# A change to a kernel

A Trainium2 kernel in raw Bass. Each change is traced through the code before it is run; then its result is given, and at the end why.

## The inputs

From the reference program:

~~~python
kernel_name = 'mk_seq_preln_d2_jaxref_r8_29e18d'
~~~

The reference program's inputs, by name, type and shape:

~~~text
L0_attn_x: float32 [8, 512, 128]
L0_attn_Wd_q_w: float32 [128, 64]
L0_attn_Wd_q_b: float32 [64]
L0_attn_Wu_q_w: float32 [64, 128]
L0_attn_Wu_q_b: float32 [128]
L0_attn_Wq_r_w: float32 [64, 128]
L0_attn_Wq_r_b: float32 [128]
L0_attn_Wk_r_w: float32 [128, 128]
L0_attn_Wk_r_b: float32 [128]
L0_attn_Wd_kv_w: float32 [128, 64]
L0_attn_Wd_kv_b: float32 [64]
L0_attn_Wu_k_w: float32 [64, 128]
L0_attn_Wu_k_b: float32 [128]
L0_attn_Wu_v_w: float32 [64, 128]
L0_attn_Wu_v_b: float32 [128]
L0_attn_Wo_w: float32 [128, 128]
L0_attn_Wo_b: float32 [128]
L0_ffn_gate_w: float32 [8, 128]
L0_ffn_gate_bias: float32 [8]
L0_ffn_w1: float32 [8, 128, 128]
L0_ffn_w3: float32 [8, 128, 128]
L0_ffn_w2: float32 [8, 128, 128]
L0_ffn_sw1: float32 [256, 128]
L0_ffn_sw3: float32 [256, 128]
L0_ffn_sw2: float32 [128, 256]
L1_attn_w_qkv: float32 [192, 128]
L1_attn_w_proj: float32 [128, 128]
L1_attn_q_gain: float32 [16]
L1_ffn_gate_w: float32 [6, 128]
L1_ffn_gate_b: float32 [6]
L1_ffn_ew1: float32 [6, 128, 128]
L1_ffn_ew2: float32 [6, 128, 128]
L1_ffn_ew3: float32 [6, 128, 128]
L1_ffn_fc1: float32 [128, 128]
L1_ffn_fc2: float32 [128, 128]
L1_ffn_fc3: float32 [128, 128]
~~~

## The kernel

This version passes the check below. Parts that the changes do not touch are left out, as marked.

~~~python
from contextlib import ExitStack
import numpy as np
import concourse.bass as bass
from concourse import mybir
F32 = mybir.dt.float32
F16 = mybir.dt.float16
BF16 = mybir.dt.bfloat16
I32 = mybir.dt.int32
ALU = mybir.AluOpType
ACT = mybir.ActivationFunctionType
AX = mybir.AxisListType.X
RMAX = bass.bass_isa.ReduceOp.max
P = 128
BATCH, SEQ = 8, 512
NT = SEQ // P
HEADS, HD = 16, 8
GROUPS = 4
GH = HEADS // GROUPS
KV1 = 4
VW = 32
VH = HD + 1
EXPERTS = (8, 6)
SHARED = (2, 1)
TOTAL = tuple(e + s for e, s in zip(EXPERTS, SHARED))
SCORE_SCALE = (1.0 / float(np.sqrt(np.float32(HEADS + 64 + 64))), 1.0 / float(np.sqrt(np.float32(HD))))
SAFE = 60.0
WS = 256.0
LN_EPS = 1e-5
RMS_EPS = float(np.finfo(np.float32).eps)
MAGIC = float(0x5F3759DF)
FAR = -1e30
ROUNDS = GROUPS * NT
LAG = dict(prepare=0, rounds=1, gather=2, experts=3)
PLAN = dict(
# ... lines 35 to 46 left out
    experts=({1: "x", 4: "x", 7: "x", 10: "x", 13: "x", 16: "x", 19: "x", 22: "x", 25: "x", 27: "x", 29: "x_last"},
             {1: "x", 5: "x", 9: "x", 13: "x", 17: "x", 21: "x", 25: "x", 28: "x_last"}))
USES = dict(f_out01="AB", f_out23="AB", f_turn="A", f_project="B", f_split="A", f_logits="B", x="AB", a_turn="B", a_latent="A",
            a_rope_k="AB", a_key="A", a_value="B", a_rope_q="AB", a_query="A", a_norms="AB", a_qkv="AB",
            a_transpose="AB", w_turn="A")
OB, AB, BB, YB = 4, 5, 6, 7
PLACES = ((0, 1, 2, 3), (0, 1, 4, 5))
def build(nc, t, out):
    ctx = ExitStack()
    with ctx:
        def sb(name, shape, dt=F32):
            return ctx.enter_context(nc.sbuf_tensor(name, shape, dt))
# ... lines 59 to 78 left out
        tern = sb("tern", [P, 5 * 64])
        up_hi = sb("up_hi", [P, sum(TOTAL) * 2 * P], F16)
        up_lo = sb("up_lo", [P, sum(TOTAL) * 2 * P], F16)
        down = sb("down", [P, sum(TOTAL) * P])
        gw_hi = sb("gw_hi", [P, 2 * 8], F16)
        gw_lo = sb("gw_lo", [P, 2 * 8], F16)
        x_in = sb("x_in", [P, NT, P])
        x_att = [sb(f"x_att{n}", [P, NT, P]) for n in range(2)]
        x_mix = [sb(f"x_mix{n}", [P, NT, P]) for n in range(2)]
        a_xn = sb("a_xn", [P, NT, P])
        xnT = sb("xnT", [P, SEQ])
# ... lines 90 to 117 left out
        a_mv = sb("a_mv", [P, NT, 2])
        a_s = sb("a_s", [P, 4, 80])
        o_s = sb("o_s", [P, 4, 8])
        f_st = sb("f_st", [P, NT, 6])
        f_mv = sb("f_mv", [P, NT, 2])
        f_s = sb("f_s", [P, 4, 8])
        f_xn = sb("f_xn", [P, NT, P])
        f_hi = [sb(f"f_hi{l}", [P, SEQ], F16) for l in range(2)]
        f_lo = [sb(f"f_lo{l}", [P, SEQ], F16) for l in range(2)]
        r = sb("r", [P, 8, 32])
        gate = [sb(f"gate{n}", [P, NT, 8]) for n in range(2)]
        work = sb("work", [P, 16, SEQ])
        th, u, v = work[:, 0:2, :], work[:, 2:4, :], work[:, 4:6, :]
        ps = ctx.enter_context(nc.psum_tensor("ps", [P, 8, 512], F32))
        NUP = sum(TOTAL) * 2 * P
        raw = work[:].rearrange("p a b -> p (a b)")
        up_raw, gw_raw = raw[:, 0:NUP], raw[:, 8 * SEQ + 3 * P:8 * SEQ + 3 * P + 16]
        tern_raw = raw[0:64, 9 * SEQ:9 * SEQ + 5 * P].rearrange("p (s n) -> p s n", n=P)
        tern_out = raw[0:64, 11 * SEQ:11 * SEQ + 5 * P]
        tb, td, tq = (raw[0:64, k * SEQ:(k + 1) * SEQ].bitcast(BF16)[:, 0:5 * P] for k in (13, 14, 15))
        tsc = raw[0:64, 10 * SEQ + 2 * P:10 * SEQ + 3 * P].bitcast(BF16)[:, 0:10]
        tsum, lim, neg = (raw[0:64, 12 * SEQ + k * P:12 * SEQ + k * P + 10] for k in (1, 2, 3))
        COUNTS = dict(
            weights=dict(weights_split=(1,), ternary_made=(1,)),
            rounds=dict(scores_full=(32, 32), probs_made=(32, 32), probs_masked=(0, 32), values_added=(16, 16),
                        heads_copied=(4, 4)),
            prepare=dict(x_loaded=(16, 16), att_normed=(1, 1), resid_kept=(1, 1), key_made=(1, 0), query_made=(1, 0), qk_made=(0, 1),
                         hi_made=(2, 2), squares_made=(2, 2), lo_made=(2, 0), keys_placed=(192, 192),
                         queries_placed=(192, 192), shift_cleared=(1, 1), heads_masked=(1, 1), bound_made=(1, 1),
                         bound_spread=(1, 1), flag_made=(1, 1), maxima_full=(65, 65), maxima_read=(65, 65)),
            gather=dict(mix_normed=(1, 1), mix_hi_made=(1, 1), router_exp=(1, 1)),
            experts=dict(tanh_made=TOTAL, down_full=TOTAL, down_read=TOTAL, x_stored=(16, 16)))
        STAGE_OF = {name: stage for stage, names in COUNTS.items() for name in names}
        sems = {n: ctx.enter_context(nc.semaphore(n)) for n in
                list(STAGE_OF) + ["A_full", "A_read", "B_full", "B_read", "dve_step", "pool_step"]}
        loaded = ctx.enter_context(nc.semaphore("loaded"))
        weights_loaded = ctx.enter_context(nc.semaphore("weights_loaded"))
        a_full, a_read, b_full, b_read = (sems[n] for n in ("A_full", "A_read", "B_full", "B_read"))
        consts = [(ident, "ident"), (w_ct, "w_ct"), (bcol, "bcol"), (w_k, "w_k"), (w_ckv, "w_ckv"), (w_q, "w_q"),
                  (cosT, "cosT"), (sinT, "sinT"), (bv_row, "bv_row"), (bo_row, "bo_row"), (smax[:, 0:P], "blocks"),
                  (headmask, "headmask"), (causal, "causal"), (ident16, "ident16"), (w_o, "w_o")]
        weights = [(up_raw, "w_up"), (gw_raw, "gw"), (tern_raw, "w_tern"), (down, "down"),
                   (gb_row, "gb_row"), (place, "place"), (gain_row, "gain_row"), (cos1, "cos1"), (sin1, "sin1")]
        with nc.Block() as block:
            @block.gpsimd
            def _(pool):
                nc.gpsimd.memset(vals[0][:], 1.0)
                nc.gpsimd.memset(vals[1][:], 1.0).then_inc(sems["pool_step"], 1)
                pool.wait_ge(sems["pool_step"], 1)
                nc.gpsimd.memset(k_st[96:128, :, :], 0.0)
        all_sems = sorted(s.num for s in sems.values())
        assert all_sems == list(range(all_sems[0], all_sems[-1] + 1))
        def clear_all():
            nc.gpsimd.sem_clear(range(all_sems[0], all_sems[-1] + 1))
            nc.all_engine_barrier()
        clear_all()
        def slot_of(n):
            slot = {stage: (n - lag) // BATCH if 0 <= n - lag < 2 * BATCH else None for stage, lag in LAG.items()}
            return {**slot, "weights": 0 if n == 1 else None}
        def up_w(w, layer, k, b):
            i = ((TOTAL[0] if layer else 0) + k) * 2 + b
            return w[:, i * P:(i + 1) * P]
        def tile(buf, i):
            return buf[:, i * P:(i + 1) * P]
        def pieces(slot):
            halves, experts = [], 0
            for half in range(2 * ROUNDS):
                now = []
                for stage in ("weights", "prepare", "gather", "experts"):
                    if slot[stage] is not None:
                        for name in PLAN[stage][slot[stage]].get(half, "").split():
                            now.append((name, experts if name == "x" else 0))
                            experts += name == "x"
                halves.append(now)
            assert slot["experts"] is None or experts == TOTAL[slot["experts"]]
            return halves
        def run(numbers, later):
            slots = [slot_of(n) for n in numbers]
            plan = [pieces(slot) for slot in slots]
            order = [(i, p) for i, halves in enumerate(plan) for half in halves for p in half]
            def part(i, stage):
                return (numbers[i] - LAG[stage]) % 2
            def rows(i, stage, of):
                n = (numbers[i] - LAG[stage]) % BATCH + later
                return of[bass.ds(n, 1)].rearrange("a (t p) d -> p (a t) d", p=P)
            def at(name, i, k=1):
                stage = STAGE_OF[name]
                per = COUNTS[stage][name]
                assert 1 <= k <= per[slots[i][stage]], (name, i, k)
                return sum(per[s[stage]] for s in slots[:i] if s[stage] is not None) + k
            def use(bank, i, name, k=0):
                n = 0
                for j, (what, kk) in order:
                    n += bank in USES.get(what, "")
                    if (j, what, kk) == (i, name, k):
                        return n
                raise AssertionError((bank, i, name, k))
            with nc.Block() as block:
                @block.sync
                def _(sp):
                    for i, s in enumerate(slots):
                        layer = s["prepare"]
                        if layer is not None:
                            places = PLACES[part(i, "prepare")]
                            if i:
                                sp.wait_ge(sems["att_normed"], at("att_normed", i - 1))
                                sp.wait_ge(sems["resid_kept"], at("resid_kept", i - 1))
                            sp.dma_start(x_in[:], rows(i, "prepare", out if layer else t["x"]))\
                                .then_inc(sems["x_loaded"], 16)
                        if numbers[i] == 0:
                            for tile_, name in consts:
                                sp.dma_start(tile_[:], t[name]).then_inc(loaded, 16)
                            for tile_, name in weights:
                                sp.dma_start(tile_[:], t[name]).then_inc(weights_loaded, 16)
                        if layer is not None:
                            sp.wait_ge(sems["hi_made"], at("hi_made", i, 1))
                            for p0 in (0, 32):
                                for g in range(GROUPS):
                                    sp.dma_start(k_st[p0:p0 + 32, g, :], khi[32 * g:32 * g + 32, :])\
                                        .then_inc(sems["keys_placed"], 16)
                            if layer:
                                sp.wait_ge(a_read, use("A", i, "a_transpose"))
                            else:
                                sp.wait_ge(sems["lo_made"], at("lo_made", i, 1))
                            for g in range(GROUPS):
                                sp.dma_start(k_st[64:96, g, :], klo[32 * g:32 * g + 32, :])\
                                    .then_inc(sems["keys_placed"], 16)
                            sp.wait_ge(sems["hi_made"], at("hi_made", i, 2))
                            if s["rounds"] is not None:
                                sp.wait_ge(sems["scores_full"], at("scores_full", i, 4 * NT))
                            for p0 in (0, 64):
                                for g in range(GROUPS):
                                    sp.dma_start(q_st[p0:p0 + 32, places[g], :], qhi[32 * g:32 * g + 32, :])\
                                        .then_inc(sems["queries_placed"], 16)
                            if layer:
                                sp.wait_ge(b_read, use("B", i, "a_transpose"))
                            else:
                                sp.wait_ge(sems["lo_made"], at("lo_made", i, 2))
                            for g in range(GROUPS):
                                sp.dma_start(q_st[32:64, places[g], :], qlo[32 * g:32 * g + 32, :])\
                                    .then_inc(sems["queries_placed"], 16)
                        if s["experts"] is not None:
                            sp.wait_ge(sems["down_read"], at("down_read", i, TOTAL[s["experts"]]))
                            sp.dma_start(rows(i, "experts", out), x_mix[part(i, "experts")][:]).then_inc(sems["x_stored"], 16)
                    ends = [i for i, s in enumerate(slots) if s["experts"] is not None]
                    if ends:
                        sp.wait_ge(sems["x_stored"], at("x_stored", ends[-1], 16))
                @block.gpsimd
                def _(pool):
                    def mask(i, j, half):
                        kb = j % NT
                        pool.wait_ge(sems["probs_made"], at("probs_made", i, 2 * j + half + 1))
                        d = prob[:, j % 3, 2 * half:2 * half + 2, kb * P:(kb + 1) * P]
                        nc.gpsimd.affine_select(out=d, in_=d, compare_op=ALU.is_ge, fill=0.0, base=0,
                                                pattern=[[0, 2], [1, P]], channel_multiplier=-1)\
                            .then_inc(sems["probs_masked"], 1)
                    def keep_residual(i, layer):
                        pool.wait_ge(sems["att_normed"], at("att_normed", i))
                        if slots[i]["gather"] is not None:
                            pool.wait_ge(b_read, use("B", i, "f_project"))
                        keep = x_att[part(i, "prepare")]
                        if layer == 0:
                            nc.gpsimd.tensor_tensor(keep[:], x_in[:], bo_row[:, None, :].to_broadcast([P, NT, P]),
                                                    ALU.add).then_inc(sems["resid_kept"], 1)
                        else:
                            nc.gpsimd.tensor_copy(keep[:], x_in[:]).then_inc(sems["resid_kept"], 1)
                    def clear_shift(i, layer):
                        pool.wait_ge(sems["resid_kept"], at("resid_kept", i))
                        if slots[i]["rounds"] == 1 and masked[0]:
                            pool.wait_ge(sems["probs_masked"], at("probs_masked", i, masked[0]))
                        if slots[i]["rounds"] is not None:
                            pool.wait_ge(sems["scores_full"], at("scores_full", i, 4 * NT))
                        nc.gpsimd.memset(q_st[96:128, 0:2, :], 0.0)
                        own = PLACES[part(i, "prepare")][2]
                        nc.gpsimd.memset(q_st[96:128, own:own + 2, :], 0.0).then_inc(sems["shift_cleared"], 1)
                        pool.wait_ge(sems["shift_cleared"], at("shift_cleared", i))
                    def spread_bound(i):
                        pool.wait_ge(sems["bound_made"], at("bound_made", i))
                        nc.gpsimd.partition_all_reduce(norms[:, 3:4], norms[:, 2:3], P, RMAX).then_inc(sems["bound_spread"], 1)
                    if numbers[0] == 0:
                        pool.wait_ge(loaded, 16 * len(consts))
                    for i, s in enumerate(slots):
                        masked = [0]
                        for half in range(2 * ROUNDS):
                            if s["rounds"] == 1:
                                mask(i, half // 2, half % 2)
                                masked[0] = half + 1
                            for name, k in plan[i][half]:
                                if name == "a_query" or name == "a_gain":
                                    clear_shift(i, s["prepare"])
                                elif name == ("a_latent" if s["prepare"] == 0 else "a_qkv"):
                                    keep_residual(i, s["prepare"])
                                elif name == "a_norms":
                                    spread_bound(i)
                @block.scalar
                def _(act):
                    A = nc.scalar.activation
                    def exponentials(i, layer, j, half):
                        q0 = (j % NT) * P if layer else 0
                        if j >= 3:
                            act.wait_ge(sems["values_added"], at("values_added", i, j - 2))
                        elif i and slots[i - 1]["rounds"] is not None:
                            act.wait_ge(sems["values_added"], at("values_added", i - 1, ROUNDS))
                        act.wait_ge(sems["scores_full"], at("scores_full", i, 2 * j + half + 1))
                        A(prob[:, j % 3, 2 * half:2 * half + 2, q0:SEQ], ps[:, 2 * half:2 * half + 2, q0:SEQ], ACT.Exp,
                          scale=SCORE_SCALE[layer]).then_inc(sems["probs_made"], 1)
                    def turn_norm(i):
                        act.wait_ge(b_full, use("B", i, "a_turn"))
                        A(xnT[:], ps[:, BB, :], ACT.Copy).then_inc(b_read, 1)
                    def latent(i):
                        act.wait_ge(a_full, use("A", i, "a_latent"))
                        A(ctT[:], ps[:, AB, :], ACT.Identity, bias=bcol[:, 0:1]).then_inc(a_read, 1)
                    def qkv(i):
                        for half, (bank, full, read) in enumerate(((AB, a_full, a_read), (BB, b_full, b_read))):
                            two = ps[:, bank, 0:384].rearrange("p (t n) -> p t n", n=192)
                            act.wait_ge(full, use("AB"[half], i, "a_qkv"))
                            A(qk[:, 2 * half:2 * half + 2, :], two[:, :, 0:160], ACT.Copy)
                            to = vals[part(i, "prepare")][:, 2 * half:2 * half + 2, 0:KV1 * VH]
                            A(to.rearrange("p t (k d) -> p t k d", d=VH)[:, :, :, 0:HD],
                              two[:, :, 160:192].rearrange("p t (k d) -> p t k d", d=HD), ACT.Copy).then_inc(read, 1)
                    def split(i, layer, n):
                        f, bank, hi, sq = ((kf, AB, khi, ksq), (qf, BB, qhi, qsq))[n]
                        if layer == 0:
                            made = ("key_made", "query_made")[n]
                            act.wait_ge(sems[made], at(made, i))
                            src = f[:]
                        else:
                            act.wait_ge((a_full, b_full)[n], use("AB"[n], i, "a_transpose"))
                            src = ps[:, bank, :]
                        A(hi[:], src, ACT.Copy).then_inc(sems["hi_made"], 1)
                        act.wait_ge(sems["hi_made"], at("hi_made", i, n + 1))
                        A(sq[:], hi[:], ACT.Square).then_inc(sems["squares_made"], 1)
                    def turn_out(i):
                        act.wait_ge(a_full, use("A", i, "f_turn"))
                        A(yT[:], ps[:, AB, :], ACT.Copy).then_inc(a_read, 1)
                    def mix_hi(i, layer):
                        act.wait_ge(a_full, use("A", i, "f_split"))
                        A(f_hi[part(i, "gather")][:], ps[:, AB, :], ACT.Copy).then_inc(sems["mix_hi_made"], 1)
                    def router_exp(i, layer):
                        n = NT * EXPERTS[layer]
                        act.wait_ge(b_read, use("B", i, "f_logits"))
                        A(r[:, 1, 0:n], r[:, 0, 0:n], ACT.Exp, scale=-1.0 if layer else 1.0 / WS)\
                            .then_inc(sems["router_exp"], 1)
                    def expert(i, layer, k):
                        act.wait_ge(a_full, use("A", i, "x", k))
                        if k >= 2:
                            act.wait_ge(a_read, use("A", i, "x", k - 2))
                        A(th[:, k % 2, :], ps[:, AB, :], ACT.Tanh, scale=0.5 / WS).then_inc(sems["tanh_made"], 1)
                    if numbers[0] == 0:
                        act.wait_ge(loaded, 16 * len(consts))
                    for i, s in enumerate(slots):
                        for j in range(2 * ROUNDS):
                            if s["rounds"] is not None:
                                exponentials(i, s["rounds"], j // 2, j % 2)
                            for name, k in plan[i][j]:
                                if name == "a_turn":
                                    turn_norm(i)
                                elif name == "a_latent":
                                    latent(i)
                                elif name == "a_qkv":
                                    qkv(i)
                                elif name in ("a_split_k", "a_split_q"):
                                    split(i, s["prepare"], 0 if name == "a_split_k" else 1)
                                elif name == "f_turn":
                                    turn_out(i)
                                elif name == "f_split":
                                    mix_hi(i, s["gather"])
                                elif name == "f_scores":
                                    router_exp(i, s["gather"])
                                elif name == "x":
                                    expert(i, s["experts"], k)
                @block.vector
                def _(dve):
                    done = [0]
                    def step(ins):
                        done[0] += 1
                        ins.then_inc(sems["dve_step"], 1)
                    def settle():
                        dve.wait_ge(sems["dve_step"], done[0])
                    def link(ins):
                        step(ins)
                        settle()
                    V = nc.vector
                    def rsqrt(val, y, tmp):
                        yi, vi = y.bitcast(I32), val.bitcast(I32)
                        link(V.tensor_scalar(yi, vi, 1, None, ALU.logical_shift_right))
                        link(V.tensor_scalar(yi, yi, -1.0, MAGIC, ALU.mult, ALU.add))
                        for _ in range(3):
                            link(V.scalar_tensor_tensor(tmp, y, -0.5, y, ALU.mult, ALU.mult))
                            link(V.tensor_tensor(tmp, tmp, val, ALU.mult))
                            link(V.scalar_tensor_tensor(y, tmp, 1.5, y, ALU.add, ALU.mult))
                    def norm_stats(src, st, mv, s):
                        for b in range(NT):
                            step(V.bn_stats(st[:, b, :], src[:, b, :]))
                        settle()
                        for b in range(NT):
                            step(V.bn_aggr(mv[:, b, :], st[:, b, :]))
                        settle()
                        link(V.tensor_scalar(s[:, 0, 0:NT], mv[:, :, 1], LN_EPS, None, ALU.add))
                    def norm_apply(src, dst, mv, s, name):
                        rsqrt(s[:, 0, 0:NT], s[:, 1, 0:NT], s[:, 2, 0:NT])
                        link(V.scalar_tensor_tensor(s[:, 3, 0:NT], mv[:, :, 0], -1.0, s[:, 1, 0:NT], ALU.mult, ALU.mult))
                        for b in range(NT):
                            last = V.tensor_scalar(dst[:, b, :], src[:, b, :], s[:, 1, b:b + 1], s[:, 3, b:b + 1],
                                                   ALU.mult, ALU.add)
                        last.then_inc(sems[name], 1)
                    def rope_parts(i, name, cols):
                        dve.wait_ge(a_full, use("A", i, name))
                        V.scalar_tensor_tensor(ropeA[:, 0:SEQ], ps[:, AB, :], bcol[:, cols[0]:cols[0] + 1], cosT[:],
                                               ALU.add, ALU.mult).then_inc(a_read, 1)
                        dve.wait_ge(b_full, use("B", i, name))
                        V.scalar_tensor_tensor(ropeB[:, 0:SEQ], ps[:, BB, :], bcol[:, cols[1]:cols[1] + 1], sinT[:],
                                               ALU.add, ALU.mult).then_inc(b_read, 1)
                        dve.wait_ge(b_read, use("B", i, name))
                    def rope_sum(i, name, col, dst, made):
                        dve.wait_ge(a_full, use("A", i, name))
                        V.scalar_tensor_tensor(ropeA[:, 0:SEQ], ps[:, AB, :], bcol[:, col:col + 1], ropeA[:, 0:SEQ],
                                               ALU.add, ALU.add).then_inc(a_read, 1)
                        dve.wait_ge(a_read, use("A", i, name))
                        V.tensor_tensor(dst[:], ropeA[:, 0:SEQ], ropeB[:, 0:SEQ], ALU.add).then_inc(sems[made], 1)
                        dve.wait_ge(sems[made], at(made, i))
                    def values0(i):
                        dve.wait_ge(b_full, use("B", i, "a_value"))
                        to = vals[part(i, "prepare")][:, :, 0:HEADS * VH].rearrange("p t (h d) -> p t h d", d=VH)
                        V.tensor_tensor(to[:, :, :, 0:HD], ps[:, BB, :].rearrange("p (t h d) -> p t h d", t=NT, d=HD),
                                        bv_row[:].rearrange("p (h d) -> p h d", d=HD)[:, None, :, :]
                                        .to_broadcast([P, NT, HEADS, HD]), ALU.add).then_inc(b_read, 1)
                    n1 = NT * 20
                    def square_heads(i):
                        dve.wait_ge(b_read, use("B", i, "a_qkv"))
                        flat = qk[:].rearrange("p t (h d) -> p (t h) d", d=HD)
                        sqv = ropeA[:].rearrange("p (h d) -> p h d", d=HD)
                        link(V.tensor_tensor(sqv, flat, flat, ALU.mult))
                        link(V.tensor_reduce(a_s[:, 0, 0:n1], sqv, AX, ALU.add))
                        link(V.tensor_scalar(a_s[:, 0, 0:n1], a_s[:, 0, 0:n1], 1.0 / HD, RMS_EPS, ALU.mult, ALU.add))
                    def rms_heads():
                        rsqrt(a_s[:, 0, 0:n1], a_s[:, 1, 0:n1], a_s[:, 2, 0:n1])
                        flat = qk[:].rearrange("p t (h d) -> p (t h) d", d=HD)
                        link(V.tensor_tensor(qn[:].rearrange("p t (h d) -> p (t h) d", d=HD), flat,
                                             a_s[:, 1, 0:n1][:, :, None].to_broadcast([P, n1, HD]), ALU.mult))
                    def rope1():
                        for b in range(NT):
                            q4 = qn[:, b, :].rearrange("p (h d) -> p h d", d=HD)
                            A_ = ropeA[:, b * 160:(b + 1) * 160].rearrange("p (h d) -> p h d", d=HD)
                            B_ = ropeB[:, b * 160:(b + 1) * 160].rearrange("p (h d) -> p h d", d=HD)
                            step(V.tensor_tensor(A_, q4, cos1[:, b, None, :].to_broadcast([P, 20, HD]), ALU.mult))
                            step(V.tensor_tensor(B_[:, :, 0:4], q4[:, :, 4:8],
                                                 sin1[:, b, None, 0:4].to_broadcast([P, 20, 4]), ALU.mult))
                            step(V.tensor_tensor(B_[:, :, 4:8], q4[:, :, 0:4],
                                                 sin1[:, b, None, 4:8].to_broadcast([P, 20, 4]), ALU.mult))
                        settle()
                    def finish1():
                        A_ = ropeA[:].rearrange("p (t n) -> p t n", n=160)
                        B_ = ropeB[:].rearrange("p (t n) -> p t n", n=160)
# ... lines 472 to 477 left out
                        V.tensor_copy(kf[:].rearrange("p (k g d) -> p k g d", g=GH, d=HD),
                                      ktok[:, :, None, :].to_broadcast([P, NT * KV1, GH, HD])).then_inc(sems["qk_made"], 1)
                    def low_part(i, layer, n):
                        f, bank, hi, lo = ((kf, AB, khi, klo), (qf, BB, qhi, qlo))[n]
                        dve.wait_ge(sems["hi_made"], at("hi_made", i, n + 1))
                        V.tensor_tensor(lo[:], ps[:, bank, :] if layer else f[:], hi[:], ALU.subtract)\
                            .then_inc((a_read, b_read)[n] if layer else sems["lo_made"], 1)
                    def guard_bound(i):
                        dve.wait_ge(a_full, use("A", i, "a_norms"))
                        V.tensor_reduce(norms[:, 0:1], ps[:, AB, :], AX, ALU.max).then_inc(a_read, 1)
                        dve.wait_ge(b_full, use("B", i, "a_norms"))
                        V.tensor_reduce(norms[:, 1:2], ps[:, BB, :], AX, ALU.max).then_inc(b_read, 1)
                        dve.wait_ge(b_read, use("B", i, "a_norms"))
                        V.tensor_tensor(norms[:, 2:3], norms[:, 0:1], norms[:, 1:2], ALU.mult).then_inc(sems["bound_made"], 1)
# ... lines 492 to 503 left out
                    def guard_flag(i, layer):
                        dve.wait_ge(sems["bound_spread"], at("bound_spread", i))
                        V.tensor_scalar(flag[:], norms[:, 3:4], (0.98 * SAFE / SCORE_SCALE[layer]) ** 2, None,
                                        ALU.is_le).then_inc(sems["flag_made"], 1)
# ... lines 508 to 539 left out
                    def copy_heads(i, layer, g):
                        dve.wait_ge(sems["values_added"], at("values_added", i, 4 * g + 4))
                        if g == 0 and slots[i]["gather"] is not None:
                            dve.wait_ge(b_full, use("B", i, "f_out23"))
                        V.tensor_copy(o_sb[:, g, :], ps[:, OB, :]).then_inc(sems["heads_copied"], 1)
                    def scale_out(i, b):
                        bank, full, read, c = ((AB, a_full, a_read, "A"), (BB, b_full, b_read, "B"))[b % 2]
                        dve.wait_ge(full, use(c, i, "f_out01" if b < 2 else "f_out23"))
                        o = ps[:, bank, :].rearrange("p (h w) -> p h w", w=VW)
                        link(V.reciprocal(rden[:, b, :], o[:, :, HD]))
                        V.tensor_tensor(y_tok[:, b, :].rearrange("p (h d) -> p h d", d=HD), o[:, :, 0:HD],
                                        rden[:, b, :][:, :, None].to_broadcast([P, HEADS, HD]), ALU.mult).then_inc(read, 1)
                    def rms_out(i):
                        dve.wait_ge(b_read, use("B", i, "f_out23"))
                        y_sq = ropeA[:, 0:SEQ].rearrange("p (t n) -> p t n", n=P)
                        link(V.tensor_tensor(y_sq, y_tok[:], y_tok[:], ALU.mult))
                        link(V.tensor_reduce(o_s[:, 0, 0:NT], y_sq, AX, ALU.add))
                        link(V.tensor_scalar(o_s[:, 0, 0:NT], o_s[:, 0, 0:NT], 1.0 / P, RMS_EPS, ALU.mult, ALU.add))
                        rsqrt(o_s[:, 0, 0:NT], o_s[:, 1, 0:NT], o_s[:, 2, 0:NT])
                    def add_out(i, layer):
                        x_a, x_m = x_att[part(i, "gather")], x_mix[part(i, "gather")]
                        dve.wait_ge(b_full, use("B", i, "f_project"))
                        if i and slots[i - 1]["experts"] is not None:
                            dve.wait_ge(sems["x_stored"], at("x_stored", i - 1, 16))
                        if layer == 0:
                            V.tensor_tensor(x_m[:].rearrange("p t d -> p (t d)"), ps[:, BB, :],
# ... lines 566 to 572 left out
                    def mix_lo(i, layer):
                        dve.wait_ge(sems["mix_hi_made"], at("mix_hi_made", i))
                        n = part(i, "gather")
                        V.tensor_tensor(f_lo[n][:], ps[:, AB, :], f_hi[n][:], ALU.subtract).then_inc(a_read, 1)
                    def router_logits(i, layer):
                        E = EXPERTS[layer]
# ... lines 579 to 589 left out
                    def choose(i, layer, part_):
                        E = EXPERTS[layer]
                        n = NT * E
                        v3 = lambda k: r[:, k, 0:n].rearrange("p (t e) -> p t e", e=E)
                        col = lambda k: f_s[:, k, 0:NT]
                        wide = lambda a: a[:, :, None].to_broadcast([P, NT, E])
                        places = place[:, layer, 0:n].rearrange("p (t e) -> p t e", e=E)
                        if part_ == 0:
                            dve.wait_ge(sems["router_exp"], at("router_exp", i))
                            if layer == 0:
                                link(V.tensor_reduce(col(0), v3(1), AX, ALU.add))
                                link(V.reciprocal(col(1), col(0)))
                                link(V.tensor_tensor(v3(2), v3(1), wide(col(1)), ALU.mult))
                                link(V.tensor_tensor(v3(3), v3(2), gb_row[:, 0, None, 0:E].to_broadcast([P, NT, E]),
                                                     ALU.add))
                            else:
                                link(V.tensor_scalar(r[:, 1, 0:n], r[:, 1, 0:n], 1.0, None, ALU.add))
                                link(V.reciprocal(r[:, 2, 0:n], r[:, 1, 0:n]))
                                link(V.tensor_copy(r[:, 3, 0:n], r[:, 2, 0:n]))
                        if part_ < 2:
                            link(V.tensor_reduce(col(0), v3(3), AX, ALU.max))
                            link(V.tensor_tensor(v3(4), v3(3), wide(col(0)), ALU.is_equal))
                            link(V.tensor_tensor(v3(4), v3(4), places, ALU.mult))
                            link(V.tensor_reduce(col(0), v3(4), AX, ALU.max))
                            link(V.tensor_tensor(v3(5 + part_), v3(4), wide(col(0)), ALU.is_equal))
                            if part_ == 0:
                                link(V.scalar_tensor_tensor(v3(3), v3(5), FAR, v3(3), ALU.mult, ALU.add))
                            return
                        link(V.tensor_tensor(v3(5), v3(5), v3(6), ALU.add))
                        to = gate[part(i, "gather")][:, :, 0:E]
                        if layer == 0:
                            link(V.tensor_tensor(to, v3(2), v3(5), ALU.mult))
                        else:
                            link(V.tensor_tensor(v3(2), v3(2), v3(5), ALU.mult))
                            link(V.tensor_reduce(col(0), v3(2), AX, ALU.add))
                            link(V.tensor_scalar(col(0), col(0), 1e-8, None, ALU.add))
                            link(V.reciprocal(col(1), col(0)))
                            link(V.tensor_tensor(to, v3(2), wide(col(1)), ALU.mult))
                    def expert(i, layer, k):
                        dve.wait_ge(sems["tanh_made"], at("tanh_made", i, k + 1))
                        if k >= 2:
                            dve.wait_ge(b_read, use("B", i, "x", k - 2))
                        V.scalar_tensor_tensor(u[:, k % 2, :], th[:, k % 2, :], 1.0, ps[:, AB, :],
                                               ALU.add, ALU.mult).then_inc(a_read, 1)
                        dve.wait_ge(b_full, use("B", i, "x", k))
                        dve.wait_ge(a_read, use("A", i, "x", k))
                        if k >= 2:
                            dve.wait_ge(sems["down_full"], at("down_full", i, k - 1))
                        V.scalar_tensor_tensor(v[:, k % 2, :], u[:, k % 2, :], 0.5 / (WS * WS), ps[:, BB, :],
                                               ALU.mult, ALU.mult).then_inc(b_read, 1)
                    def split_weights():
                        dve.wait_ge(weights_loaded, 16 * len(weights))
                        link(V.tensor_scalar(up_hi[:], up_raw, WS, None, ALU.mult))
                        V.scalar_tensor_tensor(up_lo[:], up_raw, WS, up_hi[:], ALU.mult, ALU.subtract)
                        link(V.tensor_scalar(gw_hi[:], gw_raw, WS, None, ALU.mult))
                        V.scalar_tensor_tensor(gw_lo[:], gw_raw, WS, gw_hi[:],
                                               ALU.mult, ALU.subtract).then_inc(sems["weights_split"], 1)
# ... lines 647 to 657 left out
                            c = slice(g * 64, (g + 1) * 64)
                            step(V.tensor_scalar(tq[:, c], tb[:, c], lim[:, g:g + 1], None, ALU.is_gt))
                            step(V.tensor_scalar(td[:, c], tb[:, c], neg[:, g:g + 1], None, ALU.is_lt))
                        settle()
                        link(V.tensor_tensor(tq, tq, td, ALU.subtract))
                        for g in range(10):
                            c = slice(g * 64, (g + 1) * 64)
                            step(V.tensor_scalar(tq[:, c], tq[:, c], tsc[:, g:g + 1], None, ALU.mult))
                        settle()
                        link(V.tensor_tensor(td, tq, tb, ALU.subtract))
                        link(V.tensor_tensor(tq, tb, td, ALU.add))
                        V.tensor_copy(tern_out, tq).then_inc(sems["ternary_made"], 1)
                    def add_expert(i, layer, k):
                        dve.wait_ge(sems["down_full"], at("down_full", i, k + 1))
                        if k:
                            dve.wait_ge(sems["down_read"], at("down_read", i, k))
                        n, e = part(i, "experts"), k - SHARED[layer]
                        if e < 0:
                            V.tensor_tensor(x_mix[n][:].rearrange("p t d -> p (t d)"), ps[:, YB, :],
                                            x_mix[n][:].rearrange("p t d -> p (t d)"), ALU.add).then_inc(sems["down_read"], 1)
                            return
                        for b in range(NT):
                            last = V.scalar_tensor_tensor(x_mix[n][:, b, :], ps[:, YB, b * P:(b + 1) * P],
                                                          gate[n][:, b, e:e + 1], x_mix[n][:, b, :], ALU.mult, ALU.add)
                        last.then_inc(sems["down_read"], 1)
                    for i, s in enumerate(slots):
                        for half in range(2 * ROUNDS):
                            if s["rounds"] is not None and half > 1 and half % (2 * NT) == 1:
                                copy_heads(i, s["rounds"], half // (2 * NT) - 1)
                            for name, k in plan[i][half]:
                                if name == "a_stats":
                                    dve.wait_ge(sems["x_loaded"], at("x_loaded", i, 16))
                                    norm_stats(x_in, a_st, a_mv, a_s)
                                elif name == "a_norm":
                                    norm_apply(x_in, a_xn, a_mv, a_s, "att_normed")
                                    if numbers[i] == 0:
                                        dve.wait_ge(loaded, 16 * len(consts))
# ... lines 695 to 737 left out
                                elif name == "f_stats":
                                    norm_stats(x_mix[part(i, "gather")], f_st, f_mv, f_s)
                                elif name == "f_norm":
                                    norm_apply(x_mix[part(i, "gather")], f_xn, f_mv, f_s, "mix_normed")
                                elif name == "f_split":
                                    mix_lo(i, s["gather"])
                                elif name == "f_logits":
                                    router_logits(i, s["gather"])
                                elif name[:-1] == "f_choose":
                                    choose(i, s["gather"], int(name[-1]))
                                elif name == "x":
                                    expert(i, s["experts"], k)
                                    if k:
                                        add_expert(i, s["experts"], k - 1)
                                elif name == "x_last":
                                    add_expert(i, s["experts"], TOTAL[s["experts"]] - 1)
                        if s["rounds"] is not None:
                            copy_heads(i, s["rounds"], GROUPS - 1)
                @block.tensor
                def _(pe):
                    mm = nc.tensor.matmul
                    def scores(i, layer, j):
                        g, kb = divmod(j, NT)
                        place_ = PLACES[part(i, "rounds")][g]
                        keys = place_ * SEQ + kb * P
                        q0 = kb * P if layer else 0
                        for half in range(2):
                            if j:
                                pe.wait_ge(sems["probs_made"], at("probs_made", i, 2 * (j - 1) + half + 1))
                            elif i and slots[i - 1]["rounds"] is not None:
                                pe.wait_ge(sems["probs_made"], at("probs_made", i - 1, 2 * ROUNDS))
                            for hh in (2 * half, 2 * half + 1):
# ... lines 770 to 772 left out
                    def values(i, layer, j):
# ... lines 774 to 776 left out
                        pe.wait_ge(sems[made], at(made, i, 2 * j + 2))
                        if kb == 0 and g:
                            pe.wait_ge(sems["heads_copied"], at("heads_copied", i, g))
                        elif kb == 0 and i and slots[i - 1]["rounds"] is not None:
                            pe.wait_ge(sems["heads_copied"], at("heads_copied", i - 1, GROUPS))
                        for hh in range(GH):
                            head = VH * (g if layer else g * GH + hh)
                            vh = vals[part(i, "rounds")][:, kb, head:head + VW]
                            last = mm(ps[32 * hh:32 * hh + 32, OB, q0:SEQ], vh, prob[:, j % 3, hh, q0:SEQ],
                                      start=kb == 0, stop=kb == NT - 1)
                        last.then_inc(sems["values_added"], 1)
                    def free(i, name, k=0):
                        if "A" in USES[name]:
                            if use("A", i, name, k) > 1:
                                pe.wait_ge(a_read, use("A", i, name, k) - 1)
                        if "B" in USES[name]:
                            if use("B", i, name, k) > 1:
                                pe.wait_ge(b_read, use("B", i, name, k) - 1)
                    def turn(bank, src, full):
                        for b in range(NT):
                            last = nc.tensor.transpose(ps[:, bank, b * P:(b + 1) * P], src[:, b, :], ident[:])
                        last.then_inc(full, 1)
                    def norms_up(i):
                        free(i, "a_norms")
                        pe.wait_ge(sems["squares_made"], at("squares_made", i, 1))
                        mm(ps[:, AB, :], blockones[:], ksq[:], start=True, stop=True).then_inc(a_full, 1)
                        pe.wait_ge(sems["squares_made"], at("squares_made", i, 2))
                        mm(ps[:, BB, :], blockones[:], qsq[:], start=True, stop=True).then_inc(b_full, 1)
                    def qkv(i):
                        pe.wait_ge(b_read, use("B", i, "a_turn"))
                        free(i, "a_qkv")
                        for b in range(NT):
                            c = 192 * (b % 2)
                            last = mm(ps[:, AB + b // 2, c:c + 192], tile(xnT, b), tern[:, 0:192], start=True, stop=True)
                            if b % 2:
                                last.then_inc((a_full, b_full)[b // 2], 1)
                    def shift(i, layer):
# ... lines 814 to 821 left out
                        with pe.If(small == 0):
                            n = 0
                            for g in range(GROUPS):
                                for hh in range(GH):
                                    for b in range(NT):
# ... lines 827 to 829 left out
                                        w = (b + 1) * P if layer else SEQ
                                        own = PLACES[part(i, "prepare")][g]
                                        mm(ps[:, AB + n % 2, 0:w], q_st[:, own, b * P:(b + 1) * P],
                                           k_head[:, hh, own * SEQ:own * SEQ + w],
# ... lines 834 to 871 left out
                    def down_to(i, layer, k):
                        pe.wait_ge(b_read, use("B", i, "x", k))
                        if k:
                            pe.wait_ge(sems["down_read"], at("down_read", i, k))
                        elif i and slots[i - 1]["experts"] is not None:
                            pe.wait_ge(sems["down_read"], at("down_read", i - 1, TOTAL[slots[i - 1]["experts"]]))
                        n = (TOTAL[0] if layer else 0) + k
                        for b in range(NT):
                            last = mm(ps[:, YB, b * P:(b + 1) * P], v[:, k % 2, b * P:(b + 1) * P], down[:, n * P:(n + 1) * P],
                                      start=True, stop=True)
                        last.then_inc(sems["down_full"], 1)
                    if numbers[0] == 0:
                        pe.wait_ge(loaded, 16 * len(consts))
# ... lines 885 to 975 left out
def lay_out(i):
# ... lines 977 to 982 left out
    A, F, G, H = "L0_attn_", "L0_ffn_", "L1_attn_", "L1_ffn_"
# ... lines 984 to 1029 left out
    for layer, e in enumerate(EXPERTS):
        place[layer, 0:NT * e] = np.tile(np.arange(e, 0, -1), NT)
# ... lines 1032 to 1044 left out
def kernel(**inputs):
# ... lines 1046 to 1049 left out
    t = {n: nc.dram_tensor("in_" + n, a.shape, mybir.dt.from_np(a.dtype), kind="ExternalInput").ap()
         for n, a in arrays.items()}
    out = nc.dram_tensor("out", (BATCH, SEQ, P), F32, kind="ExternalOutput").ap()
# ... lines 1053 to 1056 left out
~~~

## The check

Each version is built for the chip and then run in the instruction-level simulator with its race detector on. The run must end, and the outputs must be finite and agree with the reference within bounds. A version can fail by a data race, a semaphore race, a deadlock, NaN or inf, wrong values, a read of memory that it has not written, or a refusal by the build. The simulator fills memory that was never written with NaN and refuses most reads of bytes that still belong to an earlier tile. The race detector takes semaphore waits and drains, with what follows from them, as order. Queue order serves between TensorE's matmuls and transposes, except in the row-tile case below; on another engine it does not order a compute instruction's write after an earlier compute instruction's read, whatever the distance. It also counts as data races, when nothing orders them, two engines on one PSUM bank and 32-partition quadrant, reads included; two matmuls from different row tiles of one tiling mode into one bank and quadrant; and two Pool instructions in which different Q7 cores both read or both write the same 16 partitions, the cores being counted from each operand's start partition. A wait on an engine's compute instruction covers its earlier compute instructions. Most reads of SBUF or PSUM bytes last written under another tensor's name are refused, padding included.

## Change 1, to the kernel above

~~~diff
--- before.py
+++ after.py
@@ -127,7 +127,8 @@
         r = sb("r", [P, 8, 32])
         gate = [sb(f"gate{n}", [P, NT, 8]) for n in range(2)]
         work = sb("work", [P, 16, SEQ])
-        th, u, v = work[:, 0:2, :], work[:, 2:4, :], work[:, 4:6, :]
+        th, u, v, y = (work[:, k:k + 2, :] for k in (0, 2, 4, 6))
+        y = y.rearrange("p k (t d) -> p k t d", d=P)
         ps = ctx.enter_context(nc.psum_tensor("ps", [P, 8, 512], F32))
         NUP = sum(TOTAL) * 2 * P
         raw = work[:].rearrange("p a b -> p (a b)")
@@ -146,7 +147,7 @@
                          queries_placed=(192, 192), shift_cleared=(1, 1), heads_masked=(1, 1), bound_made=(1, 1),
                          bound_spread=(1, 1), flag_made=(1, 1), maxima_full=(65, 65), maxima_read=(65, 65)),
             gather=dict(mix_normed=(1, 1), mix_hi_made=(1, 1), router_exp=(1, 1)),
-            experts=dict(tanh_made=TOTAL, down_full=TOTAL, down_read=TOTAL, x_stored=(16, 16)))
+            experts=dict(tanh_made=TOTAL, down_full=TOTAL, down_read=TOTAL, gated=EXPERTS, joined=TOTAL, x_stored=(16, 16)))
         STAGE_OF = {name: stage for stage, names in COUNTS.items() for name in names}
         sems = {n: ctx.enter_context(nc.semaphore(n)) for n in
                 list(STAGE_OF) + ["A_full", "A_read", "B_full", "B_read", "dve_step", "pool_step"]}
@@ -257,7 +258,7 @@
                                 sp.dma_start(q_st[32:64, places[g], :], qlo[32 * g:32 * g + 32, :])\
                                     .then_inc(sems["queries_placed"], 16)
                         if s["experts"] is not None:
-                            sp.wait_ge(sems["down_read"], at("down_read", i, TOTAL[s["experts"]]))
+                            sp.wait_ge(sems["joined"], at("joined", i, TOTAL[s["experts"]]))
                             sp.dma_start(rows(i, "experts", out), x_mix[part(i, "experts")][:]).then_inc(sems["x_stored"], 16)
                     ends = [i for i, s in enumerate(slots) if s["experts"] is not None]
                     if ends:
@@ -283,6 +284,8 @@
                             nc.gpsimd.tensor_copy(keep[:], x_in[:]).then_inc(sems["resid_kept"], 1)
                     def clear_shift(i, layer):
                         pool.wait_ge(sems["resid_kept"], at("resid_kept", i))
+                        if added[0]:
+                            pool.wait_ge(sems["joined"], at("joined", i, added[0]))
                         if slots[i]["rounds"] == 1 and masked[0]:
                             pool.wait_ge(sems["probs_masked"], at("probs_masked", i, masked[0]))
                         if slots[i]["rounds"] is not None:
@@ -294,10 +297,23 @@
                     def spread_bound(i):
                         pool.wait_ge(sems["bound_made"], at("bound_made", i))
                         nc.gpsimd.partition_all_reduce(norms[:, 3:4], norms[:, 2:3], P, RMAX).then_inc(sems["bound_spread"], 1)
+                    def add_expert(i, layer, k):
+                        pool.wait_ge(sems["down_read"], at("down_read", i, k + 1))
+                        n, e = part(i, "experts"), k - SHARED[layer]
+                        if e >= 0:
+                            nc.gpsimd.tensor_tensor(y[:, k % 2, :, :], y[:, k % 2, :, :],
+                                                    gate[n][:, :, e:e + 1].to_broadcast([P, NT, P]), ALU.mult)\
+                                .then_inc(sems["gated"], 1)
+                            pool.wait_ge(sems["gated"], at("gated", i, e + 1))
+                        if k:
+                            pool.wait_ge(sems["joined"], at("joined", i, k))
+                        nc.gpsimd.tensor_tensor(x_mix[n][:], y[:, k % 2, :, :], x_mix[n][:], ALU.add)\
+                            .then_inc(sems["joined"], 1)
+                        added[0] = k + 1
                     if numbers[0] == 0:
                         pool.wait_ge(loaded, 16 * len(consts))
                     for i, s in enumerate(slots):
-                        masked = [0]
+                        masked, added = [0], [0]
                         for half in range(2 * ROUNDS):
                             if s["rounds"] == 1:
                                 mask(i, half // 2, half % 2)
@@ -307,6 +323,10 @@
                                     clear_shift(i, s["prepare"])
                                 elif name == ("a_latent" if s["prepare"] == 0 else "a_qkv"):
                                     keep_residual(i, s["prepare"])
+                                elif name == "x" and k:
+                                    add_expert(i, s["experts"], k - 1)
+                                elif name == "x_last":
+                                    add_expert(i, s["experts"], TOTAL[s["experts"]] - 1)
                                 elif name == "a_norms":
                                     spread_bound(i)
                 @block.scalar
@@ -363,6 +383,12 @@
                         if k >= 2:
                             act.wait_ge(a_read, use("A", i, "x", k - 2))
                         A(th[:, k % 2, :], ps[:, AB, :], ACT.Tanh, scale=0.5 / WS).then_inc(sems["tanh_made"], 1)
+                    def copy_down(i, k):
+                        act.wait_ge(sems["down_full"], at("down_full", i, k + 1))
+                        if k >= 2:
+                            act.wait_ge(sems["joined"], at("joined", i, k - 1))
+                        A(y[:, k % 2, :, :].rearrange("p t d -> p (t d)"), ps[:, YB, :], ACT.Copy)\
+                            .then_inc(sems["down_read"], 1)
                     if numbers[0] == 0:
                         act.wait_ge(loaded, 16 * len(consts))
                     for i, s in enumerate(slots):
@@ -386,6 +412,10 @@
                                     router_exp(i, s["gather"])
                                 elif name == "x":
                                     expert(i, s["experts"], k)
+                                    if k:
+                                        copy_down(i, k - 1)
+                                elif name == "x_last":
+                                    copy_down(i, TOTAL[s["experts"]] - 1)
                 @block.vector
                 def _(dve):
                     done = [0]
@@ -667,19 +697,6 @@
                         link(V.tensor_tensor(td, tq, tb, ALU.subtract))
                         link(V.tensor_tensor(tq, tb, td, ALU.add))
                         V.tensor_copy(tern_out, tq).then_inc(sems["ternary_made"], 1)
-                    def add_expert(i, layer, k):
-                        dve.wait_ge(sems["down_full"], at("down_full", i, k + 1))
-                        if k:
-                            dve.wait_ge(sems["down_read"], at("down_read", i, k))
-                        n, e = part(i, "experts"), k - SHARED[layer]
-                        if e < 0:
-                            V.tensor_tensor(x_mix[n][:].rearrange("p t d -> p (t d)"), ps[:, YB, :],
-                                            x_mix[n][:].rearrange("p t d -> p (t d)"), ALU.add).then_inc(sems["down_read"], 1)
-                            return
-                        for b in range(NT):
-                            last = V.scalar_tensor_tensor(x_mix[n][:, b, :], ps[:, YB, b * P:(b + 1) * P],
-                                                          gate[n][:, b, e:e + 1], x_mix[n][:, b, :], ALU.mult, ALU.add)
-                        last.then_inc(sems["down_read"], 1)
                     for i, s in enumerate(slots):
                         for half in range(2 * ROUNDS):
                             if s["rounds"] is not None and half > 1 and half % (2 * NT) == 1:
@@ -747,10 +764,6 @@
                                     choose(i, s["gather"], int(name[-1]))
                                 elif name == "x":
                                     expert(i, s["experts"], k)
-                                    if k:
-                                        add_expert(i, s["experts"], k - 1)
-                                elif name == "x_last":
-                                    add_expert(i, s["experts"], TOTAL[s["experts"]] - 1)
                         if s["rounds"] is not None:
                             copy_heads(i, s["rounds"], GROUPS - 1)
                 @block.tensor
~~~

### Trace

1. Hunks in order.
- `th, u, v, y` are cut from `work`. `y` is rows 6:8, raw columns 3072 to 4095, viewed as [P, 2, 4, 128].
- `COUNTS` gains `gated=EXPERTS` (8, 6) and `joined=TOTAL` (10, 7), giving two new semaphores.
- SP's store waits on `joined` instead of `down_read`.
- Pool `clear_shift` gains a wait on `joined`.
- Pool gains `add_expert` (multiply in place on `y`, then add into `x_mix`) and a counter `added`.
- Pool calls it at "x" with k > 0 and at "x_last".
- ACT gains `copy_down`, from bank YB = 7 to `y[:, k % 2]`, incrementing `down_read`, and calls it at the same plan places.
- DVE loses `add_expert`, both calls and its `down_full` and `down_read` waits.

2. Does `y` overlap live bytes? `NUP` = 17*2*128 = 4352, so `up_raw` covers rows 6 and 7. Those bytes are loaded for the weights, and `split_weights` reads them in slot 1. Experts begin in slot 3. `gw_raw` starts at 4480 and the printed ternary views at row 9 or higher. The tensor name stays `work`. ACT writes `y` before Pool first reads it, because Pool waits for `down_read` k+1. The printed lines show no overlap with later use; lines 59 to 117 are partly left out.

3. Are the operands legal? Pool touches `y`, `gate` and `x_mix`, all fp32 SBUF starting at partition 0. ACT reads fp32 PSUM, 512 columns in one bank. The Trainium skill's PSUM page forbids GpSimd in PSUM, and no Pool operand is there. The shapes are [P, 4, 128] with `gate` as [P, 4, 1] broadcast. Legal.

4. Values. With layer 0 and k = 0, 1, e is -2 and -1, so there is only an add. At k = 2, e = 0: multiply by gate column 0, wait `gated` 1, then `joined` 2, then add. At k = 9, e = 7 and `gated` is 8, within the count. Layer 1 runs k = 0 to 6 and e up to 5, `gated` 6. The arithmetic matches the removed form up to rounding.

5. Pool hazards. The multiply reads ACT's bytes after `down_read`. The add waits for the multiply through `gated`, and `x_mix` is chained through `joined`. For `clear_shift`, the memset starts at partition 96, so its cores differ from those of the adds. `joined` at `added[0]` orders the current slot. If no add came yet, the `resid_kept` wait names a Pool instruction after the previous slot's adds and covers them. Closed by those two waits.

6. Are `gate` and `x_mix` ready for Pool? DVE writes them in the previous slot. Pool's `down_read` wait leads back through `down_full` to PE's `b_read` for this expert, which is a later DVE increment. Covered.

7. Can DVE overwrite them too soon? The experts' part in slot n is (n-3)%2, and gather reuses that part in slot n+1. There `add_out` waits `x_stored` of slot i-1, whose DMA waited for `joined` TOTAL, and `choose` comes after it because its logits depend on this mix. Closed by `sp.wait_ge(sems["joined"], ...)`.

8. What did DVE lose with the old waits? `v[:, 0]` of a new slot was last read by PE's `down_to` of the old slot. DVE waits `b_full` of x 0, a later PE instruction, before writing `v`. The Trainium skill's TensorE page says matmuls complete in program order. `u` and `th` are reached after `a_full` of x 0, behind PE's old `b_read` wait in `down_to`. Both remain ordered.

9. Bank 7. PE writes YB for k after `down_read` k; for k = 0 it waits for the previous slot's TOTAL. ACT reads after `down_full`. No bank conflict.

10. Does ACT overwrite `y` while Pool still reads it? Inside a slot, k = 2 waits `joined` 1 (expert 0 done), k = 5 waits 4 and k = 9 waits 8. Correct distance. For k = 0 and k = 1 the code has only `if k >= 2:` and no branch for the previous slot. In a layer 0 slot, experts 8 and 9 last used `y[0]` and `y[1]`; in layer 1, experts 6 and 5 did. PE's cross-slot wait is on `down_read`, which says ACT copied, not that Pool finished reading. An indirect path is needed.

11. Indirect paths, slot by slot. When slot i-1 has rounds of layer 1, Pool's mask of half 31 follows x_last (half 28 or 29). ACT waits `values_added` of i-1 before its early exponentials, and through the masks this covers Pool's adds. When prepare runs in slot i, SP waited `joined` TOTAL before loading `x_in`, so DVE's `a_stats` is after it. That protects `copy_down` if `a_stats` precedes x 0's DVE work; the prepare plan is left out. For 16 to 17, DVE's final `copy_heads` of slot 16 gives a path through the masks.

12. Slot 17 to 18: `slot_of(18)` has prepare, rounds and gather None, experts layer 1. Slot 17 has gather and experts only, so Pool has no masks there. In slot 18 ACT runs `expert` and `copy_down`; DVE runs `expert`; PE runs x and `down_to`. The printed waits among them ahead of copies 0 and 1 are on `a_full`, `b_full`, `a_read`, `b_read`, `tanh_made`, `down_full` and `down_read`. None depends on `joined` of slot 17 beyond 5. Pool reads and writes `y[0]` for expert 6 of slot 17, and `copy_down(18, 0)` writes `y[0]` with nothing between. The last `joined` ACT waited for in slot 17 is 5, experts 0 to 4, so expert 5's `y[1]` against `copy_down(18, 1)` is equally open. Distance in time gives no order to the detector.

13. Would a block boundary hide this? The calls of `run` are left out. If 17 and 18 are in separate runs, the boundary orders them; if they share one, the race is certain. The `slots[i - 1]["experts"]` branches and `ends[-1]` show that runs hold several expert slots.

14. Deadlock? Pool can now hold ACT through `joined`, and Pool itself waits for `scores_full` 16 in `clear_shift` and for `f_project` in `keep_residual`. If those places lie well before the halves that satisfy them, a cycle could close. The prepare and gather plans are left out, so no cycle is shown. Pool's increments of `joined` come from one engine, in sequence; no semaphore race appears.

15. Weighing. Values, legality, bank 7 and the reuse of `gate` and `x_mix` close. The open place is ACT's write of `y` for k = 0 and 1 across slots, bare in the final pair unless a block boundary falls there. A data race on `work` is the forecast; a deadlock from Pool's new place in ACT's chain ranks second.

Verdict before the run: it fails with a data race (chance of passing: 35 in 100).

### Result

The version failed with a data race.

~~~text
RaceCondition: Single-core race (core 0)
WRITE(work) without proper synchronization with prior op READ(work) which is Pool instruction #595, but this WRITE is only synchronized with Pool instructions through #591.
Prior Instruction I-15547 :  PL TensorTensor wait:S[joined]>=13 out=[dt.float32@x_mix0_set:[[512, 128], [1, 512]]] in=[dt.float32@work_set+3072:[[8192, 128], [1, 512]], dt.float32@x_mix0_set:[[512, 128], [1, 512]]] op=AluOpType.add  update:S[joined]++1
Current Instruction I-15765 : ACT Activation wait:S[down_full]>=15 out=[dt.float32@work_set+3072:[[8192, 128], [1, 512]]] in=[dt.float32@ps_set+3584:[[4096, 128], [1, 512]], 0, 1, 0] func=ActivationFunctionType.Copy  update:S[down_read]++1
~~~

## Trying a fix

Step 12 found it: Pool's `joined`>=13 is 7+6, the add of expert 6 reading `y[0]` at 3072; ACT's `down_full`>=15 is 7+7+1, the next slot's `copy_down` 0. That write needs the old slot's `joined` total; the first two copies take it.

~~~diff
--- before.py
+++ after.py
@@ -388,4 +388,6 @@
                         if k >= 2:
                             act.wait_ge(sems["joined"], at("joined", i, k - 1))
+                        elif i and slots[i - 1]["experts"] is not None:
+                            act.wait_ge(sems["joined"], at("joined", i - 1, TOTAL[slots[i - 1]["experts"]]))
                         A(y[:, k % 2, :, :].rearrange("p t d -> p (t d)"), ps[:, YB, :], ACT.Copy)\
                             .then_inc(sems["down_read"], 1)
~~~

For k = 0 and 1, ACT now waits for every add of the previous expert slot, covering both halves of `y` after 10 or 7 experts. Those Pool adds depend on no later-slot ACT instruction, so the wait should close no cycle. `joined` keeps its counts and no memory is added. The race came in a layer 1 slot following two others, likely near the end, leaving little room for a hidden fault. Chance of passing: 90 in 100.

The patched version passed the check.

The run confirms that the added `elif` cures the fault under the simulator's race detector; it was not run on a chip. Copy 0 after a layer 0 slot needs only `joined` 9 of 10, so waiting for the total also orders it after expert 9's multiply and add, which use the other half of `y`. After a layer 1 slot, copy 0 needs all 7. The branch serves both copies, and no run tested it for copy 1 alone.

## Why change 1 failed

The rule is the checker's: a write must be ordered, by waits or what follows from them, after another engine's earlier read of the same bytes. `down_read` now says only that ACT has copied the bank, while `joined` says that Pool has finished with the buffer. Before the change `y` did not exist: DVE read YB directly, and `down_read` meant that the expert was already added. The Trainium skill's overview calls unsynchronised access by independent engines a real hazard, so a chip could also add the wrong expert's data. That was not run.

The trace in hindsight. Step 12 decided it, down to ACT's last wait at `joined` 5. The message's #591 fits the add which that wait covers: a multiply and an add for each of the two later experts lead to #595.

Step 11 rested on the left-out prepare plan and on the partly left-out wait in `values`. Step 13 left the grouping of slots open because the calls of `run` are not printed. The message settles it for the reported pair: its counts, which run on from slot to slot, put both sides in the same block. The missing rounds make slots 17 and 18 the likely pair.

Step 14's deadlock doubt is settled for the simulator: the patched version keeps these waits, adds one, and ends. The open `y[1]` write for k = 1 in step 12 is not named by the message; the same `elif` covers it.

To carry over. When a consumer is split so that one engine fills a double buffer and another drains it, check the first two writes of each new slot against the drain of the previous one. Do this above all in the final slots, where the other stages whose waits gave indirect order are absent.
